# A change to a kernel

A Trainium2 kernel in raw Bass. Each change is traced through the code before it is run; then its result is given, and at the end why.

## The inputs

From the reference program:

~~~python
kernel_name = 'mk_flamingo_gated_d1_seqx_r4_55e778'
~~~

The reference program's inputs, by name, type and shape:

~~~text
x: float32 [4, 512, 512]
itok_BxS_13_99985: int32 [4, 512]
ctx_2048: float32 [4, 512, 512]
g_xattn: float32 [1]
g_ffn: float32 [1]
L0_ffn_gate_w: float32 [1408, 512]
L0_ffn_up_w: float32 [1408, 512]
L0_ffn_down_w: float32 [512, 1408]
L0_ffn_gate_s: float32 [1408]
L0_ffn_up_s: float32 [1408]
L0_ffn_down_s: float32 [512]
~~~

## The kernel

This version passes the check below. Parts that the changes do not touch are left out, as marked.

~~~python
from contextlib import ExitStack
import concourse.bass as bass
from concourse import mybir
from concourse.bass import ds
F32 = mybir.dt.float32
F32R = mybir.dt.float32r
# ... lines 7 to 12 stand in the diff
P = 128
TOKENS = 2048
D = 512
KC = D // P
EXPERTS = 4
VOCAB = 25000
PER_EXPERT = VOCAB // EXPERTS
TILES = TOKENS // P
STEPS = TILES + EXPERTS - 1
CT = TOKENS // P
INTER = 1408
IC = INTER // P
BLOCK = 4
BLOCKS = TILES // BLOCK
# ... lines 27 to 40 stand in the diff
PREP_AT = {5: 0, 6: 1, 7: 2, 8: 3}
# ... lines 42 to 54 stand in the diff
        def sb(name, shape, dt):
            return ctx.enter_context(nc.sbuf_tensor(name, shape, dt))
        def psum(name):
            return ctx.enter_context(nc.psum_tensor(name, [P, D], F32))
        def sem(name):
            return ctx.enter_context(nc.semaphore(name))
        work_base = (nc.sbuf_base + 31) // 32 * 32
# ... lines 62 to 72 stand in the diff
        bn = sb("bn", [P, 2, 6], F32)
        mv = sb("mv", [P, 1 + BLOCK, 2], F32)
        ve = sb("ve", [P, 1 + BLOCK], F32)
# ... lines 76 to 83 stand in the diff
        gidx = sb("gidx", [P, STEPS], U32)
# ... lines 85 to 97 stand in the diff
                                         offset=wgu_base + wgu_bytes - ctx_in_bytes)
        route_at = [wgu_base + 3 * 2 * INTER * 4]
        def rt(name, shape, dt):
            count = 1
            for n in shape[1:]:
                count *= n
            at = route_at[0]
            route_at[0] = (at + count * (2 if dt == FP16 else 4) + 31) // 32 * 32
            assert route_at[0] <= wgu_base + wgu_bytes - ctx_in_bytes
            return nc.alloc_sbuf_tensor_at(name, shape, dt, offset=at)
# ... lines 108 to 134 left out
        in_tile = rt("in_tile", [P, 2, STEPS, CT], FP16)
        dump = rt("dump", [P, STEPS], F32)
        empty = rt("empty", [P, STEPS], F32)
        tile_at = rt("tile_at", [1, STEPS], F32)
# ... lines 139 to 145 stand in the diff
        xt_ps, ht_ps = bank[6], bank[7]
        def hslot(c):
            return hp[2 if c == IC - 1 else c % 2]
# ... lines 149 to 154 left out
        def up_ps(i):
            return (bank[1], bank[7])[i]
        def xbuf(b):
            base = CTX_WORDS - XBUF_WORDS * (b % 2)
            return work[:, ds(base, XBUF_WORDS)]
# ... lines 160 to 180 stand in the diff
        down_landed = [sem(f"down_landed{n}") for n in range(4)]
        last_stored = [sem(f"last_stored{t}") for t in range(BLOCK)]
        def hold(eng):
            eng.sem_inc(S["held"])
        block = ctx.enter_context(nc.Block(no_gpsimd_drain=True))
        @block.sync
        def _(sp):
# ... lines 188 to 191 left out
            for e in range(2, EXPERTS):
                sp.dma_start(ctx_in[:, e], ctx_v[e]).then_inc(ctx_landed[e], 16)
            for s, src in enumerate((gate_s, up_s)):
                sp.dma_start(gs[:, s, :], src).then_inc(S["small_in"], 16)
            sp.wait_ge(S["table_loaded"], 1)
            for s, src in enumerate((g_x, g_f)):
# ... lines 198 to 251 stand in the diff
                else:
                    sp.wait_ge(S["down_lo"], c - 3)
                sp.dma_start(rows[:, down_slot(c), :], dw_v[c]).then_inc(down_landed[c % 4], 16)
            sp.wait_ge(S["down_lo"], IC)
# ... lines 256 to 263 left out
        def _(pool):
# ... lines 265 to 271 left out
            pool.memset(half_tile[:, 0, :], (P - 1) / (2 * P)).then_inc(S["consts"], 1)
            pool.memset(half_tile[:, 1, :], 0.0).then_inc(S["consts"], 1)
# ... lines 274 to 282 left out
            pool.iota(dump[:, :], pattern=[[P, STEPS]], base=TOKENS + 1, channel_multiplier=1, **exact)\
                .then_inc(S["consts"], 1)
            pool.iota(tile_at[:, :], pattern=[[P, STEPS]], base=0, channel_multiplier=0, **exact)\
                .then_inc(S["consts"], 1)
            pool.iota(shifts[:, :], pattern=[[2, PACKED]], base=0, channel_multiplier=0)\
                .then_inc(S["consts"], 1)
            pool.memset(ident[:, :], 0.0).then_inc(S["consts"], 1)
# ... lines 290 to 296 stand in the diff
                    rows[:, at, :], None, x, bass.IndirectOffsetOnAxis(ap=index, axis=0))\
                    .then_inc(landed, 16)
            def store(at, index):
                pool.indirect_dma_start(
                    scratch, bass.IndirectOffsetOnAxis(ap=index, axis=0), rows[:, at, :], None)\
                    .then_inc(S["stored"], 16)
            def inverse_std(m):
# ... lines 304 to 313 stand in the diff
            gather(ring_slot(1), gidx[:, 1:2], first_landed[1])
            gather(ring_slot(2), gidx[:, 2:3])
            inverse_std(0)
            inverse_std(1)
            pool.wait_ge(S["x_landed"], 16)
# ... lines 319 to 328 left out
            with pool.Fori(0, 2) as i:
                for j in range(RING):
# ... lines 331 to 334 left out
                    pool.wait_ge(S["stored"], 16 * (k - 1))
                    pool.tensor_copy(inow[:, 1:2], sidx[:, ds(k - 1, 1)]).then_inc(S["index_now"], 1)
                    pool.wait_ge(S["index_now"], 2 * (k - 1))
                    hold(pool)
                    gather(ring_slot(2 + j + 4), inow[:, 0:1])
                    pool.wait_ge(S["rows_ready"], k)
# ... lines 341 to 350 stand in the diff
                    gather(ring_slot(k + 4), gidx[:, k + 4:k + 5])
                pool.wait_ge(S["stored"], 16 * (k - 1))
                pool.wait_ge(S["rows_ready"], k)
                store(ring_slot(k - 1), sidx[:, k - 1:k])
            pool.wait_ge(S["oidx_ready"], 1)
# ... lines 356 to 362 stand in the diff
                    if b + 1 < BLOCKS:
                        if n:
# ... lines 365 to 368 left out
                    pool.indirect_dma_start(
                        out, bass.IndirectOffsetOnAxis(ap=oidx[:, BLOCK * b + t:BLOCK * b + t + 1], axis=0),
                        rows[:, row_slot(b, t), :], None).then_inc(done, 16)
        @block.scalar
        def _(act):
            act.wait_ge(S["consts"], 1)
            act.activation(gg[:, 0:1], half[:, :], ACT.Silu).then_inc(S["table_loaded"], 1)
            def ctx_hi(e):
# ... lines 377 to 425 stand in the diff
            def chunk(b, c):
                n = STEPS + IC * b + c
                act.wait_ge(S["hlo_ready"], n)
                for i, part in enumerate(halves(b, c)):
                    act.wait_ge(S["z_done"], n + 1 + i)
                    act.activation(sh[:, part], gate_ps(i)[:, part], ACT.Silu, scale=gs[:, 0, c:c + 1])\
                       .then_inc(S["silu_ready"], 1)
                for i, part in enumerate(halves(b, c)):
                    act.wait_ge(S["h_ready"], n + 1 + i)
                    act.activation(hslot(c)[:, 0, part], sh[:, part], ACT.Copy)\
                       .then_inc(S["hhi_ready"], 1)
            def mlp_block(b, first=False, last=False):
                for c in range(IC):
                    chunk(b, c)
                    if first:
                        for d in range(3 * c, min(3 * c + 3, IC)):
# ... lines 442 to 448 stand in the diff
            mlp_block(BLOCKS - 1, last=True)
        @block.vector
        def _(dve):
# ... lines 452 to 506 left out
            dve.tensor_copy(gidx[:, 0:1], bank[4][:, 0:1]).then_inc(S["first_ready"], 1)
# ... lines 508 to 525 left out
            dve.tensor_copy(gidx[:, 1:STEPS], of_slot[:, 1:STEPS]).then_inc(S["tables_ready"], 1)
# ... lines 527 to 545 left out
            def stats(m, at):
# ... lines 547 to 550 left out
                dve.wait_ge(S["bn_mv"], m + 1)
                dve.tensor_scalar(ve[:, 0:1], mv[:, 0, 1:2], EPS, None, ALU.add)\
                   .then_inc(S["var_ready"], 1)
            def norm(m, at):
                dve.wait_ge(S["rstd_ready"], m + 1)
                dve.wait_ge(S["xt_done"], m) if not isinstance(m, int) or m else None
# ... lines 557 to 582 stand in the diff
                    dve.wait_ge(first_landed[k], 16)
                else:
                    dve.wait_ge(S["x_landed"], 16 * (k + 1 - FIRST))
# ... lines 586 to 594 stand in the diff
                dve.wait_ge(S["y_done"], k + 1)
# ... lines 596 to 623 stand in the diff
                    e, c = n // KC, n % KC
                    dve.wait_ge(S["ctx_hi"], n + 1)
                    dve.tensor_tensor(ctx_w(e, c, 1), ctx_in[:, e, c, :], ctx_w(e, c, 0).bitcast(F32),
                                      ALU.subtract).then_inc(S["ctx_lo"], 1)
            landed(0)
            stats(0, ring_slot(0))
            ctx_lo(0, 1)
# ... lines 631 to 637 stand in the diff
            ctx_lo(4, 5)
# ... lines 639 to 645 stand in the diff
            dve.wait_ge(S["gates_ready"], 1)
            step(1)
# ... lines 648 to 697 stand in the diff
                                  ALU.subtract).then_inc(S["down_lo"], 1)
            def chunk(b, c):
                n = STEPS + IC * b + c
                for i, part in enumerate(halves(b, c)):
                    dve.wait_ge(S["silu_ready"], n + 1 + i)
                    dve.wait_ge(S["u_done"], n - STEPS + 1 + i)
                    dve.scalar_tensor_tensor(out=sh[:, part], in0=up_ps(i)[:, part],
                                             scalar=gs[:, 1, c:c + 1], in1=sh[:, part],
                                             op0=ALU.mult, op1=ALU.mult).then_inc(S["h_ready"], 1)
                for i, part in enumerate(halves(b, c)):
                    dve.wait_ge(S["hhi_ready"], n + 1 + i)
                    dve.tensor_tensor(hslot(c)[:, 1, part], sh[:, part],
# ... lines 710 to 716 stand in the diff
                if t == 2:
                    dve.wait_ge(S["rows_b"], 16 * (b + 1))
                stats(m, at)
# ... lines 720 to 728 left out
            def add(b, u):
                at = row_slot(b, (u + 2) % BLOCK)
# ... lines 731 to 742 left out
            def mlp_block(b, first=False, last=False):
                for c in range(IC):
                    chunk(b, c)
# ... lines 746 to 765 stand in the diff
            mlp_block(BLOCKS - 1, last=True)
            for u in range(BLOCK):
# ... lines 768 to 770 left out
        def _(pe):
# ... lines 772 to 784 left out
            for c in range(CT):
                if c % (CT // 2) == 0:
                    pe.wait_ge(S["low_ready"], 1 + c // (CT // 2))
                mm = pe.matmul(bank[4][:, 0:1], is_low[:, :, c], token_0[:, c:c + 1],
                               start=c == 0, stop=c == CT - 1)
            mm.then_inc(S["route_pe"], 1)
            pe.wait_ge(S["route_sb"], 3)
            for c in range(CT):
                mm = pe.matmul(bank[5][:, 0:2 * STEPS], is_low[:, :, c],
                               in_tile[:, :, :, c].rearrange("p a k -> p (a k)"),
# ... lines 795 to 805 stand in the diff
                    pe.wait_ge(S["xlo_ready"], m)
                for c in range(KC):
                    mm = pe.transpose(xt_ps[:, c * P:(c + 1) * P], xn[:, c * P:(c + 1) * P], ident[:, :])
                mm.then_inc(S["xt_done"], 1)
            def expert_product(out_ps, part, e, hi_ready, lo_ready, ctx_ready=None):
                last = len(PASSES) * KC - 1
                for n in range(last + 1):
                    (s, w), c = PASSES[n // KC], n % KC
                    if n == 0:
                        pe.wait_ge(*hi_ready)
                    if n == KC:
                        pe.wait_ge(*lo_ready)
                    if n == 2 * KC and ctx_ready:
                        pe.wait_ge(S["ctx_lo"], ctx_ready)
                    mm = pe.matmul(out_ps[:, :], part(s)[:, c * P:(c + 1) * P], ctx_w(e, c, w),
                                   start=n == 0, stop=n == last)
                return mm
            def expert(k):
# ... lines 824 to 830 stand in the diff
                for c in range(KC):
                    mm = pe.transpose(ht_ps[:, c * P:(c + 1) * P], sh[:, c * P:(c + 1) * P], ident[:, :])
                mm.then_inc(S["ht_done"], 1)
            def second_product(k, tiles_done=1, e=None):
# ... lines 835 to 842 stand in the diff
            for c in range(CT):
                mm = pe.matmul(bank[4][:, 0:TILES], is_low[:, :, c], in_tile[:, 0, 0:TILES, c],
                               start=c == 0, stop=c == CT - 1)
            mm.then_inc(S["route_pe"], 1)
            turn_x(0)
            first_product(0, 0, ctx_ready=KC)
            turn_x(1)
            pe.wait_ge(S["tables_ready"], 3)
# ... lines 851 to 860 stand in the diff
                return [pe.snap((word >> by) & (EXPERTS - 1), min_val=0, max_val=EXPERTS - 1)
# ... lines 862 to 902 stand in the diff
                                   start=n == 0, stop=n == last)
                return mm
            def down_tile(c, u, passes):
                for n, (w, s) in enumerate(passes):
                    mm = pe.matmul(acc_ps[u][:, :], hslot(c)[:, s, u * P:(u + 1) * P],
# ... lines 908 to 911 left out
            def down_product(b, c, passes):
                pe.wait_ge(S["hlo_ready"], STEPS + IC * b + c + 1)
                pe.wait_ge(S["down_lo"], c + 1)
                for u in range(BLOCK):
                    if c == 0:
                        pe.wait_ge(S["scaled"], BLOCK * b + u + 1)
                    down_tile(c, u, passes)
# ... lines 919 to 925 stand in the diff
                inner_product(u_ps, b, KC, c, passes).then_inc(S["u_done"], 1)
            def last_chunk(passes):
                b, c = BLOCKS - 1, IC - 1
# ... lines 929 to 931 left out
                for i in range(2):
                    pair = slice(2 * i, 2 * i + 2)
                    inner_product(gate_ps(i), b, 0, c, passes, pair).then_inc(S["z_done"], 1)
                    inner_product(up_ps(i), b, KC, c, passes, pair).then_inc(S["u_done"], 1)
                pe.wait_ge(S["hlo_ready"], n)
                pe.wait_ge(S["down_lo"], IC)
                for u in range(BLOCK):
                    down_tile(c - 1, u, passes)
# ... lines 940 to 952 stand in the diff
                            with pe.If(b > 0):
                                down_product(b - 1, IC - 1, passes)
                    with pe.If(b < BLOCKS - 1):
# ... lines 956 to 963 stand in the diff
                second_mlp([(0, 0), (1, 0), (0, 1)])
def kernel(x, itok_BxS_13_99985, ctx_2048, g_xattn, g_ffn, L0_ffn_gate_w, L0_ffn_up_w,
# ... lines 966 to 990 left out
~~~

## The check

Each version is built for the chip and then run in the instruction-level simulator with its race detector on. The run must end, and the outputs must be finite and agree with the reference within bounds. A version can fail by a data race, a semaphore race, a deadlock, NaN or inf, wrong values, a read of memory that it has not written, or a refusal by the build. The simulator fills memory that was never written with NaN and refuses most reads of bytes that still belong to an earlier tile.

## Change 1, to the kernel above

~~~diff
--- before.py
+++ after.py
@@ -7,6 +7,7 @@
 FP16 = mybir.dt.float16
 I32 = mybir.dt.int32
 U32 = mybir.dt.uint32
+U16 = mybir.dt.uint16
 ALU = mybir.AluOpType
 ACT = mybir.ActivationFunctionType
 AX = mybir.AxisListType.X
@@ -27,14 +28,14 @@
 PIECE = INTER // 2
 PIECES = 2 * KC * 2
 RING = 6
-ROWS = 8
+ROWS = RING + BLOCK
 ROUND = 1.5 * 2 ** 30
-CHECK_AT = 6
 FIRST = 2
+CHECKS = PIECES + IC
+STATS_AT = 10
+NORM_AT = 14
 PACKED = 15
-RAWS = 4
 EPS = 1e-5
-LO_BITS = (1 << 12) - 1
 PASSES = [(0, 0), (1, 0), (0, 1)]
 CTX_WORDS = EXPERTS * KC * 2 * D
 XBUF_WORDS = BLOCK * 2 * D
@@ -42,13 +43,13 @@
 def ring_slot(k):
     return (k + 4) % RING
 def row_slot(b, t):
-    return (RING + BLOCK * b + t) % ROWS
+    return t + RING * ((b + 1) % 2)
 def down_slot(c):
     return 2 + (c + 3) % 4
 def build(nc, x, ids, ctxT, g_x, g_f, guT, dwT, gate_s, up_s, down_s, out):
     scratch = nc.dram_tensor("x1_rows", [2 * TOKENS + STEPS * P, D], F32).ap()
     ctx_v = ctxT.rearrange("e (c p) f -> e p c f", p=P)
-    gu_v = guT.rearrange("(r p) (v n) -> p r v n", p=P, v=2)
+    gu_v = guT.rearrange("(r p) n -> p r n", p=P)
     dw_v = dwT.rearrange("(c p) h -> c p h", p=P)
     x1_v = scratch[0:TOKENS, :].rearrange("(t p) h -> p t h", p=P)
     with ExitStack() as ctx:
@@ -62,11 +63,13 @@
         work = sb("work", [P, CTX_WORDS + XBUF_WORDS], F32R)
         wgu_base = nc.sbuf_base
         wgu = sb("wgu", [P, 2 * KC, 2, INTER], F32R)
-        raw_base = nc.sbuf_base
-        raw = sb("raw", [P, RAWS, PIECE], F32)
+        parts_base = nc.sbuf_base
+        parts = sb("parts", [P, 4, D], F32R)
+        junk = sb("junk", [P, PIECE], FP16)
         rows = sb("rows", [P, ROWS, D], F32)
         xn = sb("xn", [P, D], F32)
         sh = sb("sh", [P, D], F32)
+        tmp_base = nc.sbuf_base
         tmp = sb("tmp", [P, D], F32)
         dsb = sb("dsb", [P, D], F32)
         ident = sb("ident", [P, P], F32)
@@ -76,8 +79,8 @@
         rstd = sb("rstd", [P, 1 + BLOCK], F32)
         half = sb("half", [P, 1], F32)
         gs = sb("gs", [P, 2, IC], F32)
-        lo_sums = sb("lo_sums", [P, PIECES], F32)
-        loose = sb("loose", [P, 4], F32)
+        lo_sums = sb("lo_sums", [P, CHECKS], F32)
+        loose = sb("loose", [P, 2], F32)
         flag = sb("flag", [1, 1], I32)
         gg = sb("gg", [P, 2], F32)
         tg = sb("tg", [P, 2], F32)
@@ -85,13 +88,14 @@
         sidx = sb("sidx", [P, STEPS], U32)
         oidx = sb("oidx", [P, TILES], U32)
         tiles = sb("tiles", [1, 2, STEPS], I32)
+        packed = sb("packed", [1, 2], I32)
         inow = sb("inow", [P, 2], U32)
         hp = [nc.alloc_sbuf_tensor_at(f"hp{n}", [P, 2, D], F32R, offset=at) for n, at in enumerate(
-            (raw_base, raw_base + 2 * D * 4, work_base + IC * 2 * D * 4))]
+            (parts_base, parts_base + 2 * D * 4, work_base + IC * 2 * D * 4))]
         spare = work_base + (CTX_WORDS + XBUF_WORDS // 2) * 4
-        checked = nc.alloc_sbuf_tensor_at("checked", [P, 2, D], I32, offset=spare)
-        junk = nc.alloc_sbuf_tensor_at("junk", [P, PIECE], F32, offset=spare + 2 * D * 4)
-        low_bits = tmp[:, :].bitcast(I32)
+        down_junk = nc.alloc_sbuf_tensor_at("down_junk", [P, D], FP16, offset=tmp_base)
+        checked = nc.alloc_sbuf_tensor_at("checked", [P, 2, D], F32, offset=spare)
+        wraw = nc.alloc_sbuf_tensor_at("wraw", [P, 2 * KC, 2, INTER], F32, offset=wgu_base)
         wgu_bytes = 2 * KC * 2 * INTER * 4
         ctx_in_bytes = EXPERTS * KC * D * 4
         ctx_in = nc.alloc_sbuf_tensor_at("ctx_in", [P, EXPERTS, KC, D], F32,
@@ -139,7 +143,6 @@
         owner = rt("owner", [1, 4, STEPS], F32)
         shifts = rt("shifts", [1, PACKED], I32)
         shifted = rt("shifted", [1, 2, PACKED], I32)
-        packed = rt("packed", [1, 2], I32)
         bank = [psum(f"bank{n}") for n in range(8)]
         z_ps, y_ps, g_ps, u_ps = bank[0], bank[1], bank[0], bank[1]
         acc_ps = bank[2:6]
@@ -160,21 +163,22 @@
         def xpart(b, u, s):
             base = CTX_WORDS - XBUF_WORDS * (b % 2)
             return work[:, ds(base + (2 * u + s) * D, D)]
-        def hpart(s, last=False):
-            if last:
-                return hp[0][:, s, :]
-            return work[:, CTX_WORDS + (2 + s) * D:CTX_WORDS + (3 + s) * D]
+        def tile_x(s):
+            return parts[:, s, :]
+        def tile_h(s):
+            return parts[:, 2 + s, :]
         def ctx_w(e, c, s):
             return work[:, ds(e * (KC * 2 * D) + (c * 2 + s) * D, D)]
         def down_w(c, s):
             return work[:, (c * 2 + s) * D:(c * 2 + s + 1) * D]
-        names = """ids_in small_in consts route_pe route_sb route_step tables_ready
-            piece_landed piece_hi piece_lo down_hi down_lo x_landed stored rows_a rows_b
+        names = """ids_in small_in consts route_pe route_sb route_step tables_ready low_ready first_ready
+            row_landed w_hi w_lo down_hi down_lo x_landed stored rows_a rows_b
             bn_parts bn_mv var_ready rstd_ready xn_ready xt_done xhi_ready xlo_ready
+            bn0_parts bn0_mv var0_ready rstd0_ready xn0_ready xt0_done xhi0_ready xlo0_ready
             z_done y_done silu_ready h_ready ht_done hhi_ready hlo_ready u_done rows_ready
             scaled gates_ready dsb_ready ctx_hi ctx_lo out_stored index_now held
-            check_landed bits_done sums_done loose_step loose_ready loose_counted flag_ready
-            acc_done oidx_ready table_loaded low_ready first_ready bits_clear""".split()
+            check_landed sums_done checks_done loose_step loose_ready loose_counted flag_ready
+            acc_done oidx_ready table_loaded""".split()
         S = {n: sem(n) for n in names}
         first_landed = [sem(f"first_landed{k}") for k in range(FIRST)]
         ctx_landed = [sem(f"ctx_landed{e}") for e in range(EXPERTS)]
@@ -198,54 +202,42 @@
                 sp.dma_start(gg[:, s:s + 1], src.partition_broadcast(P)).then_inc(S["small_in"], 16)
             sp.dma_start(dsb[:, :], down_s.partition_broadcast(P)).then_inc(S["small_in"], 16)
             sp.wait_ge(S["x_landed"], 16)
-            def piece_at(q):
-                return sp.snap(q % RAWS), sp.snap(q // 2), sp.snap(q % 2), sp.snap(q - RAWS + 1), sp.snap(16 * q)
-            def piece(at, row, half_):
-                sp.dma_start(raw[:, ds(at, 1), :], gu_v[:, ds(row, 1), ds(half_, 1), :])\
-                  .then_inc(S["piece_landed"], 16)
-            for q in range(RAWS):
-                if q:
-                    sp.wait_ge(S["piece_landed"], 16 * q)
-                piece(q % RAWS, q // 2, q % 2)
+            def weight_row(r):
+                if r:
+                    sp.wait_ge(S["row_landed"], 16 * r)
+                sp.dma_start(wraw[:, r, 1, :], gu_v[:, r, :]).then_inc(S["row_landed"], 16)
             def check_row(c):
-                sp.dma_start(checked[:, ds(c % 2, 1), :], dw_v[ds(c, 1)].bitcast(I32)
-                             .rearrange("c p h -> p c h")).then_inc(S["check_landed"], 16)
+                if c:
+                    sp.wait_ge(S["check_landed"], 16 * c)
+                if c >= 2:
+                    sp.wait_ge(S["checks_done"], c)
+                sp.dma_start(checked[:, c % 2, :], dw_v[c]).then_inc(S["check_landed"], 16)
+            weight_row(0)
             check_row(0)
-            sp.wait_ge(S["check_landed"], 16)
             check_row(1)
-            def next_piece(q):
-                *at, split, all_before = piece_at(q)
-                sp.wait_ge(S["piece_landed"], all_before)
-                hold(sp)
-                sp.wait_ge(S["piece_lo"], split)
-                hold(sp)
-                piece(*at)
-            checks_from = CHECK_AT + RAWS
-            with sp.Fori(RAWS, checks_from) as q:
-                next_piece(q)
-            with sp.Fori(checks_from, PIECES) as q:
-                next_piece(q)
-                before_q = CHECK_AT + RAWS - 2
-                c, c_before, c_checked = (sp.snap(q - before_q), sp.snap(16 * (q - before_q)),
-                                          sp.snap(q - before_q - 1))
-                sp.wait_ge(S["check_landed"], c_before)
-                hold(sp)
-                sp.wait_ge(S["bits_done"], c_checked)
-                hold(sp)
-                check_row(c)
-            for c in range(2 + PIECES - checks_from, IC):
-                sp.wait_ge(S["check_landed"], 16 * c)
-                sp.wait_ge(S["bits_done"], c - 1)
-                check_row(c)
+            weight_row(1)
+            check_row(2)
+            weight_row(2)
+            check_row(3)
+            sp.wait_ge(S["route_pe"], 5)
+            sp.wait_ge(S["tables_ready"], 3)
+            weight_row(3)
+            check_row(4)
+            weight_row(4)
+            sp.wait_ge(S["ctx_lo"], EXPERTS * KC)
+            for r in range(5, 2 * KC):
+                check_row(r)
+                weight_row(r)
+            check_row(8)
             def load_rows(b):
                 for half_, landed in enumerate((S["rows_a"], S["rows_b"])):
                     t = BLOCK * b + 2 * half_
                     at = row_slot(b, 2 * half_)
                     sp.dma_start(rows[:, at:at + 2, :], x1_v[:, t:t + 2, :]).then_inc(landed, 16)
-                    if b == 0 and half_ == 0:
-                        sp.wait_ge(S["stored"], 16 * 16)
             sp.wait_ge(S["stored"], 16 * (BLOCK + EXPERTS - 1))
             load_rows(0)
+            for c in range(9, IC):
+                check_row(c)
             for c in range(IC):
                 if c < 4:
                     sp.wait_ge(S["stored"], 16 * (TILES + c))
@@ -290,7 +282,6 @@
             pool.wait_ge(S["consts"], 15)
             pool.affine_select(out=ident[:, :], in_=ident[:, :], compare_op=ALU.not_equal, fill=1.0,
                                base=0, pattern=[[-1, P]], channel_multiplier=1).then_inc(S["consts"], 1)
-            pool.memset(low_bits, 0).then_inc(S["bits_clear"], 1)
             pool.wait_ge(S["consts"], 16)
             def gather(at, index, landed=S["x_landed"]):
                 pool.indirect_dma_start(
@@ -304,10 +295,10 @@
                 pool.wait_ge(S["var_ready"], m + 1)
                 pool.tensor_tensor(rstd[:, 0:1], ve[:, 0:1], half[:, :], ALU.pow)\
                     .then_inc(S["rstd_ready"], 1)
-            def first_inverse_std(t):
-                pool.wait_ge(S["var_ready"], STEPS + t + 2)
-                pool.tensor_tensor(rstd[:, 1 + t:3 + t], ve[:, 1 + t:3 + t],
-                                   half[:, :].to_broadcast([P, 2]), ALU.pow).then_inc(S["rstd_ready"], 2)
+            def first_inverse_std():
+                pool.wait_ge(S["var0_ready"], BLOCK)
+                pool.tensor_tensor(rstd[:, 1:1 + BLOCK], ve[:, 1:1 + BLOCK],
+                                   half[:, :].to_broadcast([P, BLOCK]), ALU.pow).then_inc(S["rstd0_ready"], 1)
             pool.wait_ge(S["first_ready"], 1)
             gather(ring_slot(0), gidx[:, 0:1], first_landed[0])
             pool.wait_ge(S["tables_ready"], 1)
@@ -341,10 +332,10 @@
                     hold(pool)
                     store(ring_slot(2 + j - 1), inow[:, 1:2])
             for k in range(14, STEPS + 1):
+                if k == NORM_AT:
+                    first_inverse_std()
                 if k + 2 < STEPS:
                     inverse_std(k + 2)
-                elif k < STEPS:
-                    first_inverse_std(2 * (k + 2 - STEPS))
                 if k + 4 < STEPS:
                     pool.wait_ge(S["stored"], 16 * (k - 1))
                     pool.wait_ge(S["x_landed"], 16 * (k + 4 - FIRST))
@@ -356,7 +347,7 @@
             for b in range(BLOCKS):
                 if b + 1 < BLOCKS:
                     for t in range(BLOCK):
-                        inverse_std(STEPS + BLOCK * (b + 1) + t)
+                        inverse_std(STEPS + BLOCK * b + t)
                 for u in range(BLOCK):
                     n, t = BLOCK * b + u, (u + 2) % BLOCK
                     pool.wait_ge(S["rows_ready"], STEPS + n + 1)
@@ -377,49 +368,78 @@
                 act.wait_ge(ctx_landed[e], 16)
                 for c in range(KC):
                     act.activation(ctx_w(e, c, 0), ctx_in[:, e, c, :], ACT.Copy).then_inc(S["ctx_hi"], 1)
-            def x_hi(m, b, u, turned=xt_ps):
+            def x_hi(k):
+                act.wait_ge(S["xt_done"], k + 1)
+                act.activation(tile_x(0), xt_ps[:, :], ACT.Copy).then_inc(S["xhi_ready"], 1)
+            def first_x_hi(t):
+                act.wait_ge(S["xt0_done"], t + 1)
+                act.activation(xpart(0, (t + 2) % BLOCK, 0), bank[2 + t][:, :], ACT.Copy)\
+                   .then_inc(S["xhi0_ready"], 1)
+            def next_x_hi(m, b, u):
                 act.wait_ge(S["xt_done"], m + 1)
-                act.activation(xpart(b, u, 0), turned[:, :], ACT.Copy).then_inc(S["xhi_ready"], 1)
-            def h_hi(k, last=False):
+                act.activation(xpart(b, u, 0), xt_ps[:, :], ACT.Copy).then_inc(S["xhi_ready"], 1)
+            def h_hi(k):
                 act.wait_ge(S["ht_done"], k + 1)
-                act.activation(hpart(0, last), ht_ps[:, :], ACT.Copy).then_inc(S["hhi_ready"], 1)
+                act.activation(tile_h(0), ht_ps[:, :], ACT.Copy).then_inc(S["hhi_ready"], 1)
             def silu(k):
                 act.wait_ge(S["z_done"], k + 1)
                 act.activation(sh[:, :], z_ps[:, :], ACT.Silu).then_inc(S["silu_ready"], 1)
-            def piece_hi(q):
-                act.wait_ge(S["piece_landed"], 16 * (q + 1))
-                act.activation(wgu[:, ds(q // 2, 1), 0, ds(q % 2 * PIECE, PIECE)],
-                               raw[:, ds(q % RAWS, 1), :], ACT.Copy).then_inc(S["piece_hi"], 1)
-            def piece_sum(q):
-                act.wait_ge(S["piece_lo"], q + 1)
-                act.activation(junk[:, :], wgu[:, ds(q // 2, 1), 1, ds(q % 2 * PIECE, PIECE)].bitcast(F32),
+            def weight_hi(q):
+                act.wait_ge(S["row_landed"], act.snap(16 * (q // 2 + 1)))
+                hold(act)
+                at = ds(q % 2 * PIECE, PIECE)
+                act.activation(wgu[:, ds(q // 2, 1), 0, at], wraw[:, ds(q // 2, 1), 1, at], ACT.Copy)\
+                   .then_inc(S["w_hi"], 1)
+            def low_half(words):
+                return words.bitcast(U16)[:, :, ::2]
+            def weight_check(q):
+                act.wait_ge(S["sums_done"], act.snap(q + 1))
+                hold(act)
+                act.activation(junk[:, :], low_half(wraw[:, ds(q // 2, 1), 1, ds(q % 2 * PIECE, PIECE)]),
                                ACT.Abs, accum_out=lo_sums[:, ds(q, 1)]).then_inc(S["sums_done"], 1)
+            def down_check(c):
+                act.wait_ge(S["check_landed"], act.snap(16 * (c + 1)))
+                hold(act)
+                act.wait_ge(S["checks_done"], act.snap(c + 1))
+                hold(act)
+                act.activation(down_junk[:, :], low_half(checked[:, ds(c % 2, 1), :]),
+                               ACT.Abs, accum_out=lo_sums[:, ds(c + PIECES, 1)])\
+                   .then_inc(S["checks_done"], 1)
+            act.sem_inc(S["sums_done"], 1)
+            act.sem_inc(S["checks_done"], 1)
             ctx_hi(0)
             ctx_hi(1)
-            x_hi(0, 0, 0)
+            x_hi(0)
             ctx_hi(2)
             silu(0)
-            x_hi(1, 0, 0)
+            x_hi(1)
             ctx_hi(3)
             act.wait_ge(S["small_in"], 16 * 5)
             act.activation(tg[:, :], gg[:, :], ACT.Tanh).then_inc(S["gates_ready"], 1)
-            with act.Fori(1, PIECES + 1) as k:
+            def step(k):
                 h_hi(k - 1)
-                piece_hi(k - 1)
+                weight_hi(k - 1)
+                weight_check(k - 1)
                 silu(k)
-                x_hi(k + 1, 0, 0)
-                piece_sum(k - 1)
+                x_hi(k + 1)
+            with act.Fori(1, IC + 1) as k:
+                step(k)
+                down_check(k - 1)
+            for k in range(IC + 1, 15):
+                step(k)
+            step(15)
+            first_x_hi(0)
+            step(16)
+            first_x_hi(1)
             h_hi(16)
             silu(17)
-            x_hi(18, 0, 0)
+            x_hi(18)
             h_hi(17)
-            x_hi(19, 0, 2, bank[2])
-            x_hi(20, 0, 3, bank[3])
+            first_x_hi(2)
+            first_x_hi(3)
             silu(18)
-            x_hi(21, 0, 0, bank[4])
             act.wait_ge(S["y_done"], STEPS - 1)
-            x_hi(22, 0, 1, bank[5])
-            h_hi(18, last=True)
+            h_hi(18)
             def down_hi(c):
                 act.wait_ge(down_landed[c % 4], 16 * (c // 4 + 1))
                 act.activation(down_w(c, 0), rows[:, down_slot(c), :], ACT.Copy).then_inc(S["down_hi"], 1)
@@ -442,7 +462,7 @@
                             down_hi(d)
                     if c - 1 in PREP_AT and not last:
                         t = PREP_AT[c - 1]
-                        x_hi(STEPS + BLOCK * (b + 1) + t, b + 1, (t + 2) % BLOCK)
+                        next_x_hi(STEPS + BLOCK * b + t, b + 1, (t + 2) % BLOCK)
             mlp_block(0, first=True)
             with act.Fori(1, BLOCKS - 1) as b:
                 mlp_block(b)
@@ -557,26 +577,36 @@
                 dve.tensor_scalar(xn[:, :], rows[:, ds(at, 1), :], mv[:, 0, 0:1], rstd[:, 0:1],
                                   ALU.subtract, ALU.mult).then_inc(S["xn_ready"], 1)
             def first_stats(t):
-                m = STEPS + t
-                for i in range(2):
-                    dve.bn_stats(bn[:, i, :], rows[:, row_slot(0, t + i), :]).then_inc(S["bn_parts"], 1)
-                for i in range(2):
-                    dve.wait_ge(S["bn_parts"], m + i + 1)
-                    dve.bn_aggr(mv[:, 1 + t + i, :], bn[:, i, :]).then_inc(S["bn_mv"], 1)
-                dve.wait_ge(S["bn_mv"], m + 2)
-                dve.tensor_scalar(ve[:, 1 + t:3 + t], mv[:, 1 + t:3 + t, 1], EPS, None, ALU.add)\
-                   .then_inc(S["var_ready"], 2)
+                if t % 2 == 0:
+                    dve.wait_ge((S["rows_a"], S["rows_b"])[t // 2], 16)
+                dve.bn_stats(bn[:, 1, :], rows[:, row_slot(0, t), :]).then_inc(S["bn0_parts"], 1)
+                dve.wait_ge(S["bn0_parts"], t + 1)
+                dve.bn_aggr(mv[:, 1 + t, :], bn[:, 1, :]).then_inc(S["bn0_mv"], 1)
+                dve.wait_ge(S["bn0_mv"], t + 1)
+                dve.tensor_scalar(ve[:, 1 + t:2 + t], mv[:, 1 + t, 1:2], EPS, None, ALU.add)\
+                   .then_inc(S["var0_ready"], 1)
             def first_norm(t):
-                m = STEPS + t
-                dve.wait_ge(S["rstd_ready"], m + 1)
-                if t:
-                    dve.wait_ge(S["xt_done"], m - 1)
-                dve.tensor_scalar((tmp, xn)[t % 2][:, :], rows[:, row_slot(0, t), :],
+                if t == 0:
+                    dve.wait_ge(S["rstd0_ready"], 1)
+                elif t < BLOCK - 1:
+                    dve.wait_ge(S["xt0_done"], t)
+                else:
+                    dve.wait_ge(S["xt_done"], STEPS)
+                dve.tensor_scalar((tmp, xn)[t // (BLOCK - 1)][:, :], rows[:, row_slot(0, t), :],
                                   mv[:, 1 + t, 0:1], rstd[:, 1 + t:2 + t],
-                                  ALU.subtract, ALU.mult).then_inc(S["xn_ready"], 1)
-            def x_lo(m, b, u, turned=xt_ps):
+                                  ALU.subtract, ALU.mult).then_inc(S["xn0_ready"], 1)
+            def x_lo(k):
+                dve.wait_ge(S["xhi_ready"], k + 1)
+                dve.tensor_tensor(tile_x(1), xt_ps[:, :], tile_x(0).bitcast(F32), ALU.subtract)\
+                   .then_inc(S["xlo_ready"], 1)
+            def first_x_lo(t):
+                u = (t + 2) % BLOCK
+                dve.wait_ge(S["xhi0_ready"], t + 1)
+                dve.tensor_tensor(xpart(0, u, 1), bank[2 + t][:, :], xpart(0, u, 0).bitcast(F32),
+                                  ALU.subtract).then_inc(S["xlo0_ready"], 1)
+            def next_x_lo(m, b, u):
                 dve.wait_ge(S["xhi_ready"], m + 1)
-                dve.tensor_tensor(xpart(b, u, 1), turned[:, :], xpart(b, u, 0).bitcast(F32), ALU.subtract)\
+                dve.tensor_tensor(xpart(b, u, 1), xt_ps[:, :], xpart(b, u, 0).bitcast(F32), ALU.subtract)\
                    .then_inc(S["xlo_ready"], 1)
             def landed(k):
                 if isinstance(k, int) and k < FIRST:
@@ -586,9 +616,9 @@
             def hidden(k):
                 dve.wait_ge(S["silu_ready"], k + 1)
                 dve.tensor_tensor(sh[:, :], z_ps[:, :], sh[:, :], ALU.mult).then_inc(S["h_ready"], 1)
-            def h_lo(k, last=False):
+            def h_lo(k):
                 dve.wait_ge(S["hhi_ready"], k + 1)
-                dve.tensor_tensor(hpart(1, last), ht_ps[:, :], hpart(0, last).bitcast(F32), ALU.subtract)\
+                dve.tensor_tensor(tile_h(1), ht_ps[:, :], tile_h(0).bitcast(F32), ALU.subtract)\
                    .then_inc(S["hlo_ready"], 1)
             def update(k):
                 at = ring_slot(k)
@@ -596,28 +626,13 @@
                 dve.scalar_tensor_tensor(out=rows[:, ds(at, 1), :], in0=y_ps[:, :].unsqueeze(1),
                                          scalar=tg[:, 0:1], in1=rows[:, ds(at, 1), :],
                                          op0=ALU.mult, op1=ALU.add).then_inc(S["rows_ready"], 1)
-            def piece_lo(q):
-                dve.wait_ge(S["piece_hi"], q + 1)
-                at = ds(q % 2 * PIECE, PIECE)
-                dve.tensor_tensor(wgu[:, ds(q // 2, 1), 1, at], raw[:, ds(q % RAWS, 1), :],
-                                  wgu[:, ds(q // 2, 1), 0, at].bitcast(F32), ALU.subtract)\
-                   .then_inc(S["piece_lo"], 1)
-            def check(c):
-                dve.wait_ge(S["check_landed"], 16 * (c + 1))
-                dve.wait_ge(S["bits_done"], c)
-                hold(dve)
-                dve.scalar_tensor_tensor(out=low_bits.unsqueeze(1), in0=checked[:, ds(c % 2, 1), :],
-                                         scalar=LO_BITS, in1=low_bits.unsqueeze(1),
-                                         op0=ALU.bitwise_and, op1=ALU.bitwise_or)\
-                   .then_inc(S["bits_done"], 1)
             def step(k):
                 h_lo(k - 1)
                 norm(k + 1, ring_slot(k + 1))
                 landed(k + 2)
                 stats(k + 2, ring_slot(k + 2))
-                piece_lo(k - 1)
                 hidden(k)
-                x_lo(k + 1, 0, 0)
+                x_lo(k + 1)
                 update(k - 1)
             def ctx_lo(n_from, n_to):
                 for n in range(n_from, n_to):
@@ -631,7 +646,7 @@
             norm(0, ring_slot(0))
             index_tables()
             ctx_lo(1, 3)
-            x_lo(0, 0, 0)
+            x_lo(0)
             ctx_lo(3, 4)
             landed(1)
             stats(1, ring_slot(1))
@@ -639,7 +654,7 @@
             norm(1, ring_slot(1))
             ctx_lo(5, 8)
             hidden(0)
-            x_lo(1, 0, 0)
+            x_lo(1)
             landed(2)
             stats(2, ring_slot(2))
             ctx_lo(8, 9)
@@ -648,50 +663,47 @@
             ctx_lo(9, 12)
             step(2)
             ctx_lo(12, 16)
-            with dve.Fori(3, CHECK_AT) as k:
-                step(k)
-            dve.wait_ge(S["bits_clear"], 1)
             dve.wait_ge(S["route_pe"], 5)
             dve.tensor_copy(oidx[:, :], bank[4][:, 0:TILES]).then_inc(S["oidx_ready"], 1)
-            with dve.Fori(CHECK_AT, PIECES + 1) as k:
+            with dve.Fori(3, STATS_AT) as k:
                 step(k)
-                check(k - CHECK_AT)
-            dve.wait_ge(S["bits_done"], IC)
-            dve.tensor_reduce(loose[:, 1:2], low_bits, AX, ALU.max).then_inc(S["loose_step"], 1)
+            for k in range(STATS_AT, NORM_AT):
+                step(k)
+                first_stats(k - STATS_AT)
+            step(14)
+            first_norm(0)
+            step(15)
+            first_norm(1)
+            first_x_lo(0)
+            step(16)
+            first_x_lo(1)
+            dve.wait_ge(S["sums_done"], PIECES + 1)
+            dve.wait_ge(S["checks_done"], IC + 1)
+            dve.tensor_reduce(loose[:, 0:1], lo_sums[:, :], AX, ALU.add).then_inc(S["loose_step"], 1)
             h_lo(16)
             norm(18, ring_slot(18))
-            dve.wait_ge(S["rows_a"], 16)
-            first_stats(0)
+            dve.wait_ge(S["loose_step"], 1)
+            dve.tensor_scalar(loose[:, 1:2], loose[:, 0:1], 0.0, None, ALU.not_equal)\
+               .then_inc(S["loose_ready"], 1)
+            first_norm(2)
             hidden(17)
-            x_lo(18, 0, 0)
-            dve.wait_ge(S["loose_step"], 1)
-            first_norm(0)
-            first_norm(1)
-            dve.wait_ge(S["sums_done"], PIECES)
-            dve.tensor_reduce(loose[:, 0:1], lo_sums[:, :], AX, ALU.add).then_inc(S["loose_step"], 1)
+            x_lo(18)
+            first_norm(3)
+            dve.wait_ge(S["loose_counted"], 1)
+            dve.tensor_scalar(flag[:, :], bank[5][0:1, 0:1], 0.0, None, ALU.is_lt)\
+               .then_inc(S["flag_ready"], 1)
             update(16)
-            dve.wait_ge(S["loose_step"], 2)
-            dve.tensor_tensor(loose[:, 2:3], loose[:, 0:1], loose[:, 1:2], ALU.add)\
-               .then_inc(S["loose_step"], 1)
             h_lo(17)
-            dve.wait_ge(S["loose_step"], 3)
-            dve.tensor_scalar(loose[:, 3:4], loose[:, 2:3], 0.0, None, ALU.not_equal)\
-               .then_inc(S["loose_ready"], 1)
-            x_lo(19, 0, 2, bank[2])
-            dve.wait_ge(S["rows_b"], 16)
-            first_stats(2)
-            x_lo(20, 0, 3, bank[3])
-            first_norm(2)
-            first_norm(3)
+            first_x_lo(2)
+            first_x_lo(3)
             hidden(18)
-            dve.wait_ge(S["loose_counted"], 1)
-            dve.tensor_scalar(flag[:, :], ht_ps[0:1, 0:1], 0.0, None, ALU.is_lt)\
-               .then_inc(S["flag_ready"], 1)
-            x_lo(21, 0, 0, bank[4])
-            x_lo(22, 0, 1, bank[5])
             update(17)
-            h_lo(18, last=True)
+            h_lo(18)
             update(18)
+            def weight_lo(c):
+                at = slice(c * P, (c + 1) * P)
+                dve.tensor_tensor(wgu[:, :, 1, at], wraw[:, :, 1, at], wgu[:, :, 0, at].bitcast(F32),
+                                  ALU.subtract).then_inc(S["w_lo"], 1)
             def down_lo(c):
                 dve.wait_ge(S["down_hi"], c + 1)
                 dve.tensor_tensor(down_w(c, 1), rows[:, down_slot(c), :], down_w(c, 0).bitcast(F32),
@@ -710,7 +722,7 @@
                                       hslot(c)[:, 0, part].bitcast(F32), ALU.subtract)\
                        .then_inc(S["hlo_ready"], 1)
             def prepare(b, t):
-                m = STEPS + BLOCK * b + t
+                m = STEPS + BLOCK * (b - 1) + t
                 at = row_slot(b, t)
                 if t == 0:
                     dve.wait_ge(S["rows_a"], 16 * (b + 1))
@@ -746,20 +758,22 @@
                     if first:
                         for d in range(3 * c, min(3 * c + 3, IC)):
                             down_lo(d)
+                        weight_lo(c)
                     if first and c == IC - 1:
                         dve.tensor_scalar(dsb[:, :], dsb[:, :], tg[:, 1:2], None, ALU.mult)\
                            .then_inc(S["dsb_ready"], 1)
                     if c == 0 and not first:
-                        dve.wait_ge(S["xt_done"], STEPS + BLOCK * (b + 1))
+                        dve.wait_ge(S["xt_done"], STEPS + BLOCK * b)
                         finish(b - 1)
                     if c - 1 in PREP_AT and not last:
                         t = PREP_AT[c - 1]
-                        x_lo(STEPS + BLOCK * (b + 1) + t, b + 1, (t + 2) % BLOCK)
+                        next_x_lo(STEPS + BLOCK * b + t, b + 1, (t + 2) % BLOCK)
                     if c in PREP_AT and not last:
                         if PREP_AT[c] == 0:
                             dve.wait_ge(S["rows_ready"], STEPS + BLOCK * b)
                         prepare(b + 1, PREP_AT[c])
             dve.sem_inc(S["scaled"], BLOCK)
+            dve.wait_ge(S["xt0_done"], BLOCK)
             mlp_block(0, first=True)
             with dve.Fori(1, BLOCKS - 1) as b:
                 mlp_block(b)
@@ -795,11 +809,11 @@
                                start=c == 0, stop=c == CT - 1)
             mm.then_inc(S["route_pe"], 1)
             def first_turn_x(t):
-                pe.wait_ge(S["xn_ready"], STEPS + t + 1)
+                pe.wait_ge(S["xn0_ready"], t + 1)
                 for c in range(KC):
                     mm = pe.transpose(bank[2 + t][:, c * P:(c + 1) * P],
-                                      (tmp, xn)[t % 2][:, c * P:(c + 1) * P], ident[:, :])
-                mm.then_inc(S["xt_done"], 1)
+                                      (tmp, xn)[t // (BLOCK - 1)][:, c * P:(c + 1) * P], ident[:, :])
+                mm.then_inc(S["xt0_done"], 1)
             def turn_x(m):
                 pe.wait_ge(S["xn_ready"], m + 1)
                 if not isinstance(m, int) or m:
@@ -824,7 +838,7 @@
                 return pe.value_load(tiles[0:1, 0, ds(k, 1)], min_val=0, max_val=EXPERTS - 1)
             def first_product(k, e=None, ctx_ready=None):
                 e = expert(k) if e is None else e
-                expert_product(z_ps, lambda s: xpart(0, 0, s), e, (S["xhi_ready"], k + 1),
+                expert_product(z_ps, tile_x, e, (S["xhi_ready"], k + 1),
                                (S["xlo_ready"], k + 1), ctx_ready).then_inc(S["z_done"], 1)
             def turn_h(k):
                 pe.wait_ge(S["h_ready"], k + 1)
@@ -835,8 +849,7 @@
                 e = expert(k) if e is None else e
                 if not isinstance(k, int) or k:
                     pe.wait_ge(S["rows_ready"], k)
-                expert_product(y_ps, lambda s: hpart(s, last=isinstance(k, int) and k == STEPS - 1), e,
-                               (S["hhi_ready"], k + 1), (S["hlo_ready"], k + 1))\
+                expert_product(y_ps, tile_h, e, (S["hhi_ready"], k + 1), (S["hlo_ready"], k + 1))\
                     .then_inc(S["y_done"], tiles_done)
             pe.wait_ge(S["low_ready"], 3)
             pe.wait_ge(S["route_sb"], 4)
@@ -851,10 +864,12 @@
             these, ones_before = [pe.value_load(packed[0:1, i:i + 1], min_val=0, max_val=4 ** PACKED - 1)
                                   for i in range(2)]
             turn_h(0)
-            def expert_step(k, e=None, e_before=None, ctx_ready=None):
+            def expert_step(k, e=None, e_before=None, ctx_ready=None, first=None):
                 first_product(k, e, ctx_ready)
                 turn_x(k + 1)
                 second_product(k - 1, e=e_before)
+                if first is not None:
+                    first_turn_x(first)
                 turn_h(k)
             def experts_at(k):
                 by = pe.snap(2 * (k - 1))
@@ -862,41 +877,42 @@
                         for word in (these, ones_before)]
             for k in range(1, EXPERTS):
                 expert_step(k, *experts_at(k), ctx_ready=KC * (k + 1))
-            with pe.Fori(EXPERTS, PACKED + 1) as k:
+            with pe.Fori(EXPERTS, 15) as k:
                 expert_step(k, *experts_at(k))
-            expert_step(PACKED + 1)
-            first_product(17)
+            expert_step(15, *experts_at(15), first=0)
+            expert_step(16, first=1)
+            e_17 = expert(17)
+            no_18 = pe.value_load(tiles[0:1, 1, STEPS - 1:STEPS], min_val=0, max_val=1)
+            first_product(17, e_17)
             turn_x(18)
             second_product(16)
+            pe.wait_ge(S["loose_ready"], 1)
+            pe.matmul(bank[5][0:1, 0:1], loose[:, 1:2], half[:, :], start=True, stop=True)\
+              .then_inc(S["loose_counted"], 1)
             turn_h(17)
-            first_turn_x(0)
-            first_turn_x(1)
-            def last_tiles(empty):
-                if empty:
-                    pe.wait_ge(S["xlo_ready"], STEPS)
-                    pe.sem_inc(S["z_done"], 1)
-                else:
-                    first_product(18)
-                pe.wait_ge(S["loose_ready"], 1)
-                pe.matmul(ht_ps[0:1, 0:1], loose[:, 3:4], half[:, :], start=True, stop=True)\
-                  .then_inc(S["loose_counted"], 1)
-                second_product(17, 2 if empty else 1, e=e_17)
-                first_turn_x(2)
-                first_turn_x(3)
-                pe.wait_ge(S["flag_ready"], 1)
+            first_turn_x(2)
+            pe.wait_ge(S["flag_ready"], 1)
+            first_turn_x(3)
+            has_lo = pe.value_load(flag[0:1, 0:1], min_val=0, max_val=1)
+            with pe.If(no_18 > 0):
+                pe.wait_ge(S["xlo_ready"], STEPS)
+                pe.sem_inc(S["z_done"], 1)
+                pe.sem_inc(S["ht_done"], 1)
+                second_product(17, 2, e=e_17)
+            with pe.Else():
+                first_product(18)
+                second_product(17, e=e_17)
                 turn_h(18)
-                if not empty:
-                    second_product(18)
-            e_17 = expert(17)
-            no_18 = pe.value_load(tiles[0:1, 1, STEPS - 1:STEPS], min_val=0, max_val=1)
-            with pe.If(no_18 > 0):
-                last_tiles(empty=True)
-            with pe.Else():
-                last_tiles(empty=False)
-            def inner_product(out_ps, b, row, c, passes, tiles=slice(0, BLOCK)):
+                second_product(18)
+            def inner_product(out_ps, b, row, c, passes, tiles=slice(0, BLOCK), lo_ready=None):
                 last = len(passes) * KC - 1
                 for n in range(last + 1):
                     (w, s), h = passes[n // KC], n % KC
+                    if h == 0 and w:
+                        pe.wait_ge(S["w_lo"], c + 1)
+                    if h == 0 and s and lo_ready:
+                        for wait in lo_ready:
+                            pe.wait_ge(*wait)
                     moving = xbuf(b).rearrange("p (u s h j) -> p s h u j", u=BLOCK, s=2, h=KC)[:, s, h, tiles]
                     mm = pe.matmul(out_ps[:, tiles.start * P:tiles.stop * P],
                                    wgu[:, row + h, w, c * P:(c + 1) * P], moving,
@@ -919,7 +935,12 @@
             def inner_chunk(b, c, passes):
                 n = STEPS + IC * b + c
                 pe.wait_ge(S["silu_ready"], n)
-                inner_product(g_ps, b, 0, c, passes).then_inc(S["z_done"], 1)
+                lo_ready = None
+                if c == 0:
+                    pe.wait_ge(S["xhi0_ready"], BLOCK)
+                    pe.wait_ge(S["xhi_ready"], STEPS + BLOCK * b)
+                    lo_ready = (S["xlo0_ready"], BLOCK), (S["xlo_ready"], STEPS + BLOCK * b)
+                inner_product(g_ps, b, 0, c, passes, lo_ready=lo_ready).then_inc(S["z_done"], 1)
                 if c == 0:
                     pe.wait_ge(S["rows_ready"], STEPS)
                 pe.wait_ge(S["h_ready"], n)
@@ -940,13 +961,13 @@
                     pe.wait_ge(S["hlo_ready"], n + 1 + u // 2)
                     down_tile(c, u, passes)
             def second_mlp(passes):
+                pe.wait_ge(S["h_ready"], STEPS)
                 with pe.Fori(0, BLOCKS) as b:
-                    pe.wait_ge(S["xlo_ready"], STEPS + BLOCK * (b + 1))
                     for c in range(IC - 1):
                         inner_chunk(b, c, passes)
                         if c - 1 in PREP_AT:
                             with pe.If(b < BLOCKS - 1):
-                                turn_x(STEPS + BLOCK * (b + 1) + PREP_AT[c - 1])
+                                turn_x(STEPS + BLOCK * b + PREP_AT[c - 1])
                         if c:
                             down_product(b, c - 1, passes)
                         else:
@@ -956,8 +977,6 @@
                         inner_chunk(b, IC - 1, passes)
                         down_product(b, IC - 2, passes)
                 last_chunk(passes)
-            pe.wait_ge(S["flag_ready"], 1)
-            has_lo = pe.value_load(flag[0:1, 0:1], min_val=0, max_val=1)
             with pe.If(has_lo < 1):
                 second_mlp([(0, 0), (0, 1)])
             with pe.Else():
~~~

### Trace

1. Hunks in order.
- A `U16` type is added. `ROWS` goes 8→10 and `CHECKS`=16+11=27. `row_slot` becomes `t + 6*((b+1)%2)`, and `gu_v` drops its half axis.
- `raw` goes. `parts` (4 rows), `junk` FP16, `packed` in `sb`, `down_junk` on `tmp`, `checked` F32 and `wraw` over `wgu` come in.
- New semaphores are `row_landed`, `w_hi`, `w_lo`, `checks_done` and a `...0` family for block 0.
- SP loads whole rows and down rows for checking. Pool gets `first_inverse_std` at k=14 and renumbers.
- ACT gets `weight_hi`, `weight_check` and `down_check`. DVE stats of block 0 run at steps 10-13, and `weight_lo` moves into the MLP.
- PE spreads `first_turn_x`, moves the flag matmul to bank 5, and waits `w_lo`, `xhi0`, `xlo0`.

2. Space. Large tensors: work 81920, wgu 90112, parts 8192, junk 1408, rows 20480, xn+sh+tmp+dsb 8192, ident 512. That is 210816 bytes. The small ones padded to 32: 64+64+32+32+32+96+128+32+32+32+32+96+96+64+160+32+32=1056. The sum is 211872 against 212992 usable (224 KiB less 16 KiB by the Trainium skill's SBUF page). 1120 bytes remain for whatever the builder keeps below the first tensor.

3. Does `wraw` land on live bytes? One row is 11264 bytes. Route tables start at 33792 (row 3); `ctx_in` starts at 90112-32768=57344, inside row 5. Rows 0-2 are free. Row 3 follows `wait_ge(S["route_pe"], 5)` and `tables_ready` 3. Row 5 follows `wait_ge(S["ctx_lo"], 16)`. `packed`, read by PE after `tables_ready` 3, was moved out of the area. `weight_hi` writes plane 0 of a row only after that row landed.

4. SP against ACT. `check_row(2)` needs `checks_done`≥2: the initial 1 plus `down_check(0)` at ACT k=1, which needs row 0 and check 0, both issued. `check_row(c)` needs `down_check(c-2)` at k=c-1. Row 1 is used at k=3, row 2 at k=5, row 5 at k=11, row 7 at k=15. Checks 9 and 10 follow `stored`≥112, seven tiles, while ACT wants them at k=10 and k=11, by which time tile 7 is updated. No cycle. The weight-row and check-row DMA streams each have one transfer outstanding per counter, so a multiple of 16 is unambiguous.

5. Overlays. `checked` covers words 18432-19455, which is `xpart(0,2,·)`, written by `first_x_hi(0)` and `first_x_lo(0)` after step 15; `down_check(10)` was at k=11, and `xt0_done` 1, for which `first_x_hi(0)` waits, comes after DVE's `hidden(14)`, whose wait for `silu_ready` 15 covers `down_check(10)`. `down_junk` covers `tmp`; `first_norm(0)` follows DVE step 14, whose `hidden(14)` waits `silu_ready` 15, issued on ACT after `down_check(10)`. ScalarE is strict FIFO. `hp[0]` and `hp[1]` cover `parts`; the first MLP write waits `z_done` 20, after PE's last expert product.

6. Row slots. Block 0 takes 6-9, outside the ring, so the dropped `stored` 256 wait has nothing left to guard. Four token tiles need at most 4+3=7 stores, matching the 112. Block 1 takes 0-3, and its load sits beyond `sp.wait_ge(S["down_lo"], IC)`. Down slots 5,2,3,4 wait stores 16,17,18,19, which free ring tiles 13,16,17,18.

7. Block 0 statistics. DVE `first_stats(3)` comes after step 13. Pool reaches k=14 after `store(12)`, waits `var0_ready` 4, then does `inverse_std(16)`. DVE step 14 needs only `rstd_ready` 16, given at pool k=13. `first_norm(0)` then finds `rstd0_ready` 1. `bn[:, 1]` is reused only after `bn0_mv`. `tmp` is reused after `xt0_done` 1 and 2; `xn` after `xt_done` 19 and, for block 1, after `xt0_done` 4.

8. Tail, nonempty branch. DVE gives `loose_ready` after norm 18. PE writes bank 5 and DVE reads the flag before `update(16)`. PE `turn_h(17)` waits `hidden(17)`, issued earlier than the flag. `first_turn_x(3)` overwrites bank 5 only after `flag_ready`. `oidx` left bank 4 before loop 3. ACT: `h_hi(17)`, `first_x_hi(2)`, `(3)`, `silu(18)`; PE has issued both turns before `first_product(18)`. All counts reach 19.

9. Empty branch. `pe.sem_inc(S["ht_done"], 1)` runs on the sequencer; `flag_ready` and `xlo_ready` 19 do not prove `turn_h(17)` complete. An early increment could satisfy `h_hi(17)`, waiting for 18. The branch needs an unused nineteenth tile, meaning a group boundary aligned to 128 or an empty group. With four vocabulary ranges and 2048 drawn ids that is unlikely, so this stays latent.

10. Does the low-bits branch work? With passes `(0,0),(1,0),(0,1)`, the gate product waits `w_lo`≥1 at c=0. DVE issues `weight_lo(0)` after `chunk(0, 0)`, which waits `silu_ready` 20, hence `z_done` 20, hence that same product. That is a circular wait whenever `has_lo` is 1. It is entered only if some gate, up or down word has nonzero low 16 bits. The matrices come with separate `gate_s`, `up_s`, `down_s` scales, which points to short quantised codes held as fp32, with zero low halves. Then `[(0, 0), (0, 1)]` runs and never waits `w_lo`.

11. The check itself. `low_half` gives [P,1,704] against `junk` [P,704]; for down rows it gives 512. A `U16` read by ScalarE from SBUF is aligned. The sum goes to fp32 `lo_sums`, columns 0-15 and 16-26. DVE waits 17 and 12 before reducing. Zero halves sum to 0, `not_equal` gives 0, and the flag is 0. Codes near 65535 would overflow FP16 `junk`, but `junk` is never read.

12. MLP counts. For block b, `xhi_ready` and `xlo_ready` need 19+4b. `next_x_hi(STEPS + BLOCK*b + t)` feeds block b+1, ending at 19+4(b+1). Pool, `prepare`, `turn_x` and `finish` use the same numbers. The added `h_ready` 19 wait covers bank 0. The `xlo0` wait is taken at the (0,1) pass, before `down_product` touches banks 2-5. In-place `weight_lo` follows `sums_done` 17, which `weight_check(15)` raises after `weight_hi(15)`.

13. Weighing. Steps 9 and 10 show two faulty branches, both dependent on input. The riskiest access on the common path is the row load over the route tables and `ctx_in`, closed by the `route_pe`, `tables_ready` and `ctx_lo` waits. The forecast is a pass; the main rival is a hang if the drawn weights carry low bits.

Verdict before the run: it passes the check (chance of passing: 72 in 100).

### Result

The version failed with a semaphore race.

~~~text
SemaphoreRace: PE (I-3286) increments semaphore 138:ht_done from 18 to 19 and is not ordered after Activation (I-785)'s wait for it >= 18, which can be met by PE (I-3261) (incremented it to 18) and also by this update: on hardware the wait may pass after either.
~~~

## Trying a fix

Step 9 found this fault: the message's PE I-3286 is `pe.sem_inc(S["ht_done"], 1)`, 18 to 19, and Activation I-785 is `h_hi(17)`. A repair needs the increment after that wait; `second_product(17, 2, e=e_17)` already waits `hhi_ready` 18.

~~~diff
--- before.py
+++ after.py
@@ -898,6 +898,6 @@
                 pe.wait_ge(S["xlo_ready"], STEPS)
                 pe.sem_inc(S["z_done"], 1)
+                second_product(17, 2, e=e_17)
                 pe.sem_inc(S["ht_done"], 1)
-                second_product(17, 2, e=e_17)
             with pe.Else():
                 first_product(18)
~~~

The `hhi_ready` 18 wait inside the product proves that `h_hi(17)` has passed its wait, so the moved increment is ordered. The product needs only `rows_ready` 17, `hhi_ready` 18 and `hlo_ready` 18, none of which needs `ht_done` 19, so no cycle appears. The neighbouring `z_done` increment is covered by `xlo_ready` 19. The main risk is a fault hidden later, above all the circular `w_lo` wait of step 10 should `has_lo` be 1. Chance of passing: 82 in 100.

The patched version passed the check.

The run confirms that the `ht_done` race is gone and nothing behind it fails the check; the patched version was not run on a chip. Moving the increment behind `second_product` cures the fault. It gives up only an early count: `h_hi(18)` first waits `y_done` 18, which that product raises. A wait for `hhi_ready` 18 just before the increment would also do. The sentence above that a repair needs the increment after that wait is too strict: an increment ordered after the one with which `turn_h(17)` raises `ht_done` to 18 would also be safe. The pass does not clear the `w_lo` branch.

## Why change 1 failed

For a wait for at least a count, an increment that the wait did not count races when it can meet the wait in place of one that the wait counted and is ordered neither after the wait nor after the increments that the wait counted. Here the bare `sem_inc` was ordered neither after the wait of `h_hi(17)` nor after the completion of `turn_h(17)`, which raises the count to 18. The old `last_tiles` was protected by order: `second_product(17, ...)` waits for `h_hi(17)`, and `turn_h(18)` raised `ht_done` only after it.

A chip can be harmed (not run). The Trainium skill's PSUM page says sequencer-only instructions do not wait for prior engine work to complete. The count can therefore reach 18 while the transposes still write `ht_ps`, giving ACT a colliding or incomplete read.

The trace in hindsight. Step 9 found the fault, then dropped it: the branch "needs an unused nineteenth tile, meaning a group boundary aligned to 128 or an empty group", and was called unlikely. That arithmetic was not checked. With `TOKENS` = 2048, `P` = 128 and four groups with nonzero remainders, the remainders sum to 128, 256 or 384. If each group is padded to whole tiles (the routing lines are left out, so this is inferred), the tiles used are then 16+4-1=19, 16+4-2=18 or 16+4-3=17. On that reading an empty nineteenth tile needs no aligned boundary and is the usual case if remainders are spread evenly; the message fits a run that took this branch. Step 13 repeated the error by treating the branch as off the common path.

Step 8 traced the nonempty branch correctly; there `turn_h(18)` waits `h_ready` 19, and DVE issues `hidden(18)` after `h_lo(17)`, which needs `hhi_ready` 18.

The circular wait of step 10 stands in the printed lines: the gate product waits `w_lo` 1 while `weight_lo(0)` follows `chunk(0, 0)`. The repair does not touch it, so the patched version has it too, on the `has_lo` branch (not run).

To carry over. When a bare `sem_inc` stands in for skipped work, show for every earlier wait on that semaphore that it comes after the wait or after the increments that the wait counts, and count how often the branch is taken from the tile arithmetic before calling it rare.
